# A change to a kernel

A Trainium2 kernel in raw Bass. Each change is traced through the code before it is run; then its result is given, and at the end why.

## The inputs

From the reference program:

~~~python
kernel_name = 'mk_seq_preln_d1_jaxref_r8_515cb0'
~~~

The reference program's inputs, by name, type and shape:

~~~text
L0_attn_x: float32 [8, 512, 256]
L0_attn_Wq: float32 [256, 256]
L0_attn_bq: float32 [256]
L0_attn_Wk: float32 [64, 256]
L0_attn_bk: float32 [64]
L0_attn_Wv: float32 [64, 256]
L0_attn_bv: float32 [64]
L0_attn_Wo: float32 [256, 256]
L0_attn_bo: float32 [256]
L0_ffn_gate_w: float32 [64, 256]
L0_ffn_gu_w: float32 [64, 128, 256]
L0_ffn_dp_w: float32 [64, 256, 64]
L0_ffn_sh_gate_w: float32 [64, 256]
L0_ffn_sh_up_w: float32 [64, 256]
L0_ffn_sh_down_w: float32 [256, 64]
L0_ffn_sh_gate1_w: float32 [1, 256]
~~~

## The kernel

This version passes the check below. Parts that the changes do not touch are left out, as marked.

~~~python
from contextlib import ExitStack
import numpy as np
import concourse.bass as bass
from concourse import mybir
F32 = mybir.dt.float32
F32R = mybir.dt.float32r
BF16 = mybir.dt.bfloat16
I32 = mybir.dt.int32
U32 = mybir.dt.uint32
ALU = mybir.AluOpType
ACT = mybir.ActivationFunctionType
AX = mybir.AxisListType
P = 128
BATCH, SEQ, D = 8, 512, 256
HEADS, KV_HEADS, HEAD_D = 16, 4, 16
KV_D = KV_HEADS * HEAD_D
QK_D = D + KV_D
QKV_D = D + 2 * KV_D
PAIRS_OF_HEADS = HEADS // 2
TILES = SEQ // P
TOKENS = BATCH * SEQ
ALL_TILES = TOKENS // P
KC = D // P
EXPERTS, INNER, TOP = 64, 64, 8
GU = 2 * INNER
SHARED = 2 * INNER + 1
ROUTED = TOKENS * TOP
BLOCKS = ROUTED // P + EXPERTS
ROW = D + 2 * TOP
C_IDX, C_DST = D, D + TOP
EPS = 1e-5
MASKED = -1e30
SKIP = 65536.0
C_IDENT, C_MASK1, C_MASK2, C_TRI, C_PIDX = 0, P, 2 * P, 3 * P, 4 * P
C_COS = 5 * P
C_SIN = C_COS + TILES * 8
C_NSIN = C_SIN + TILES * 8
C_BQKV = C_NSIN + TILES * 8
C_BO = C_BQKV + QKV_D
C_BLK = C_BO + D
C_DSTC = C_BLK + BLOCKS
C_DIGIT = C_DSTC + ALL_TILES * TOP
C_END = C_DIGIT + 4
def held(value):
    return max(value, 0) if isinstance(value, int) else value
def build(nc, x, const, wqkv, wo, wroute, wgu, wdp, wshd, out):
    rows_d = nc.dram_tensor("rows_d", (BLOCKS * P, ROW), F32, kind="Internal").ap()
    res_d = nc.dram_tensor("res_d", (ROUTED, D), F32, kind="Internal").ap()
    x2_d = nc.dram_tensor("x2_d", (TOKENS, D + SHARED), F32, kind="Internal").ap()
    x_v = x.rearrange("b (t p) h -> (b t) p h", p=P)
    x2_v = x2_d.rearrange("(t p) h -> t p h", p=P)
    with ExitStack() as top:
        sem = lambda n: top.enter_context(nc.semaphore(n))
        ksb = lambda n, s, d: top.enter_context(nc.sbuf_tensor(n, s, d))
        cst = ksb("cst", [P, C_END], F32)
        shd_w = ksb("shd_w", [P, D], F32)
        taken = ksb("taken", [EXPERTS, BLOCKS], F32)
        rw_all = ksb("rw_all", [P, ALL_TILES * TOP], F32)
        ident = cst[:, C_IDENT:C_IDENT + P]
        wgu_s = ksb("wgu_s", [P, EXPERTS * KC * GU], F32)
        e_w = sem("weights_in")
        waits_met = sem("waits_met")
        with ExitStack() as ctx:
            sb = lambda n, s, d: ctx.enter_context(nc.sbuf_tensor(n, s, d))
            ps = lambda n, s: ctx.enter_context(nc.psum_tensor(n, s, F32))
# ... lines 66 to 97 left out
            blank = sb("blank", [P, ROW], F32)
# ... lines 99 to 114 left out
            logit = two("logit", [P, TILES, EXPERTS], F32)
            chosen = sb("chosen", [P, TILES, EXPERTS], BF16)
            topv = sb("topv", [P, TILES, TOP], F32)
            topi = sb("topi", [P, TILES, TOP], U32)
            etop = sb("etop", [P, TILES, TOP], F32)
            esum = sb("esum", [P, TILES, 1], F32)
            erec = sb("erec", [P, TILES, 1], F32)
# ... lines 122 to 125 left out
            place = sb("place", [P, TILES, EXPERTS], F32)
            slot_f = sb("slot_f", [P, TILES, TOP], F32)
# ... lines 128 to 153 left out
            BLANKS = 8
            PIECE = BLOCKS // BLANKS
            def blanks_for(b):
                blocks = (b + 1) * SEQ * TOP // P + EXPERTS - 1
                return min(BLANKS, -(-blocks // PIECE))
            UNIT = 5
            SLOTS = PAIRS_OF_HEADS * UNIT
            PRE_AT, PRE_EVERY, PRE_PARTS = 2, 9, 11
            POST_AT, POST_EVERY, POST_PARTS = 11, 7, 8
            SCATTER_AT = 12
            FIRST_EVERY = 5
            def banks(h, par, t):
                first = isinstance(h, int) and h * 2 + par == 0
                return (ps1 if first and t % 2 else psp), (2 if first and t else 1)
# ... lines 168 to 189 left out
            def program(eng, steps):
                for name in ("main", "pre", "post", "route", "scatter", "products"):
                    steps.setdefault(name, lambda *a: None)
                for slot in range(-PRE_AT, FIRST_EVERY * (TILES - 1) + PRE_PARTS):
                    for t in range(TILES):
                        if -PRE_AT <= slot - FIRST_EVERY * t < PRE_PARTS:
                            steps["pre"](0, 0, t, slot - FIRST_EVERY * t)
                half = BATCH // 2
                beat(steps, 0, 0, behind=False, late=False)
                beat(steps, 0, 1, late=False)
                beat(steps, 1, 0)
                with eng.Fori(1, half - 1) as h:
                    beat(steps, h, 1)
                    beat(steps, h + 1, 0)
                beat(steps, half - 1, 1, pre=False)
                beat(steps, half, 0, pre=False, main=False)
                beat(steps, half, 1, pre=False, main=False, behind=False)
            block = ctx.enter_context(nc.Block())
            @block.sync
            def _(sp):
                for t in range(TILES):
                    sp.dma_start(xin[:, t, :], x_v[t]).then_inc(s_x[t], 16)
                sp.dma_start(cst[:], const).then_inc(s_const, 16)
                sp.dma_start(wqkv_s[:], wqkv).then_inc(s_const, 16)
                sp.dma_start(wo_s[:], wo).then_inc(s_late, 16)
                sp.dma_start(wroute_s[:], wroute).then_inc(s_late, 16)
                sp.dma_start(shd_w[0:INNER, :], wshd).then_inc(s_late, 16)
                def pre(h, par, t, k):
                    tile = (h * 2 + par) * TILES + t
                    if k == -PRE_AT and not (isinstance(h, int) and h * 2 + par == 0):
                        sp.wait_ge(s_xn, held(tile - TILES + 1))
                        sp.dma_start(xin[:, t, :], x_v[bass.ds(tile, 1)].rearrange("a p h -> p (a h)")
                                     ).then_inc(s_x[t], 16)
                def post(h, par, t, k):
                    tile = (h * 2 + par) * TILES + t
                    if k == 0:
                        sp.wait_ge(s_xb, held(tile - 1))
                        sp.dma_start(xr[t % 2][:], x_v[bass.ds(tile, 1)].rearrange("a p h -> p (a h)")
                                     ).then_inc(s_xr[t % 2], 16)
                    if k == 7:
                        sp.wait_ge(s_x2, tile + 1)
                        sp.wait_ge(s_pre, tile + 1)
                        sp.dma_start(x2_v[bass.ds(tile, 1)].rearrange("a p h -> p (a h)"), x2[t % 2][:]
                                     ).then_inc(s_x2out[t % 2], 16)
                program(sp, {"pre": pre, "post": post})
                sp.wait_ge(s_x2out[0], 16 * ALL_TILES // 2)
                sp.wait_ge(s_x2out[1], 16 * ALL_TILES // 2)
            @block.gpsimd
            def _(pool):
                pool.memset(blank[:, 0:C_IDX], 0.0)
                pool.memset(blank[:, C_IDX:C_DST], -1.0)
                pool.memset(blank[:, C_DST:ROW], 0.0)
                pool.memset(ones_f[:], 1.0)
                pool.memset(minus_half[:], -0.5)
                pool.memset(col[:], 0.0)
# ... lines 245 to 287 left out
                def route(h, par, k):
                    b = h * 2 + par
                    c = lambda k, n=1: col[:, k:k + n]
                    def chained(ins, step):
                        ins.then_inc(s_pool, 1)
                        pool.wait_ge(s_pool, b * STEPS + step)
                        pool.sem_inc(waits_met)
                    STEPS = 12
                    if k == 0:
                        pool.wait_ge(s_top, 4 * (b + 1))
                        pool.tensor_tensor(etop[:], topv[:], topv[:, :, 0:1].to_broadcast([P, TILES, TOP]),
                                           ALU.subtract).then_inc(s_shift, 1)
                        pool.tensor_copy(pay[par][:, :, C_IDX:C_IDX + TOP], topi[:])
                        pool.tensor_copy(pay[par][:, :, C_DST:C_DST + TOP],
                                         cst[:, bass.ds(C_DSTC + b * (TILES * TOP), TILES * TOP)]
                                         .rearrange("p (t k) -> p t k", k=TOP))
                    if k == 2:
                        pool.wait_ge(s_cnt, b + 1)
                        pool.sem_inc(waits_met)
                        chained(pool.tensor_scalar(c(5), c(4), P / 2 - 0.5, 1.0 / P, ALU.add, ALU.mult), 1)
                        chained(pool.tensor_scalar(c(5), c(5), 2.0 ** 23, None, ALU.add), 2)
# ... lines 309 to 311 left out
                        chained(pool.tensor_scalar(c(13), c(1), c(2), 1.0, ALU.add, ALU.add), 5)
                    if k == 4:
                        pool.wait_ge(s_erec, b + 1)
                        pool.tensor_tensor(rw_all[:, bass.ds(b * (TILES * TOP), TILES * TOP)]
                                           .rearrange("p (t k) -> p t k", k=TOP), etop[:],
                                           erec[:].to_broadcast([P, TILES, TOP]), ALU.mult).then_inc(s_rw, 1)
                    if k == 5:
                        pool.wait_ge(s_base, b + 1)
                        chained(pool.tensor_tensor(c(10), c(8), c(1), ALU.subtract), 6)
                        chained(pool.tensor_tensor(c(14), c(10), c(2), ALU.subtract), 7)
                        pool.tensor_tensor(diag[:], cst[0:EXPERTS, C_IDENT:C_IDENT + EXPERTS].unsqueeze(1)
                                           .to_broadcast([EXPERTS, 3, EXPERTS]),
                                           c(12, 3).unsqueeze(2).to_broadcast([EXPERTS, 3, EXPERTS]),
                                           ALU.mult).then_inc(s_diag, 1)
                        chained(pool.tensor_tensor(c(9), c(8), c(7), ALU.add), 8)
                        chained(pool.tensor_scalar(c(11), c(7), 0.0, c(14), ALU.is_gt, ALU.mult), 9)
# ... lines 328 to 330 left out
                    if k == 11:
                        pool.wait_ge(s_slot, b + 1)
                        pool.sem_inc(waits_met)
                        pool.tensor_scalar(slot_i[par][:], slot_f[:], -1.0, None, ALU.add).then_inc(s_sloti, 1)
                def scatter(h, par, n):
                    b = h * 2 + par
                    if n == 0:
                        pool.wait_ge(s_sloti, b + 1)
                        pool.wait_ge(s_rw, b + 1)
                        pool.sem_inc(waits_met)
                        for piece in range(blanks_for(b) if isinstance(b, int) else BLANKS):
                            pool.wait_ge(s_blank[piece], 16)
                    t, k = divmod(n, TOP)
                    pool.indirect_dma_start(
                        rows_d, bass.IndirectOffsetOnAxis(ap=slot_i[par][:, t, k:k + 1], axis=0),
                        pay[par][:, t, :], None).then_inc(s_scat[par], 16)
# ... lines 347 to 350 left out
            def _(pe):
# ... lines 352 to 389 left out
                def pass1(h, par, p, s):
                    U = (h * 2 + par) * PAIRS_OF_HEADS + p
# ... lines 392 to 411 left out
                def max_up(h, par, p, beside):
                    U = (h * 2 + par) * PAIRS_OF_HEADS + p
# ... lines 414 to 419 left out
                def scoresT(h, par, p, bank, at, kt, ab):
                    n = SEQ - kt * P
                    pe.matmul(ps2[:, bank, at:at + n], kT[par][:, 2 * (p // 2) + ab, kt * P:(kt + 1) * P],
                              qT[par][:, p, kt * P:SEQ], start=True, stop=False)
                    return pe.matmul(ps2[:, bank, at:at + P], ident_b[:], mask2[:], start=False, stop=True)
                def pass2(h, par, p, s):
                    U = (h * 2 + par) * PAIRS_OF_HEADS + p
# ... lines 427 to 531 left out
            def _(act):
# ... lines 533 to 569 left out
                def exps(h, par, p, s):
                    b = h * 2 + par
                    U = b * PAIRS_OF_HEADS + p
# ... lines 573 to 629 left out
            def _(dve):
# ... lines 631 to 704 left out
                def post(h, par, t, k):
# ... lines 706 to 726 left out
                    if k == 4:
# ... lines 728 to 731 left out
                        dve.tensor_scalar(pay[par][:, t, 0:D], x2[u][:, 0:D], mv2[u][:, 0:1], rstd2[u][:],
                                          ALU.subtract, ALU.mult).then_inc(s_x2n, 1)
                    if k == 7:
                        dve.wait_ge(s_pre, tile + 1)
                        dve.wait_ge(s_rw, held(b))
                        dve.sem_inc(waits_met)
                        dve.max(topv[:, t, :], logit[par][:, t, :]).then_inc(s_left, 1)
                        dve.wait_ge(s_left, tile + 1)
                        dve.sem_inc(waits_met)
                        dve.max_index(topi[:, t, :], topv[:, t, :], logit[par][:, t, :])
                        dve.match_replace(left[:, t, :], topv[:, t, :], logit[par][:, t, :], -3e38).then_inc(s_top, 1)
                        dve.wait_ge(s_top, tile + 1)
                        dve.tensor_tensor(chosen[:, t, :], left[:, t, :], logit[par][:, t, :],
                                          ALU.not_equal).then_inc(s_chosen, 1)
                def route(h, par, k):
# ... lines 747 to 769 left out
                    if k == 9:
# ... lines 771 to 778 left out
                        dve.wait_ge(s_pl, 4 * b + 3)
                        dve.tensor_tensor(place[:], place[:], chosen[:], ALU.mult).then_inc(s_pl, 1)
                    if k == 10:
                        dve.wait_ge(s_pl, 4 * b + 4)
                        dve.sem_inc(waits_met)
                        for t in range(TILES):
                            last = dve.max(slot_f[:, t, :], place[:, t, :])
                        last.then_inc(s_slot, 1)
                program(dve, {"pre": pre, "main": main, "post": post, "route": route})
        with ExitStack() as ctx:
            sb = lambda n, s, d: ctx.enter_context(nc.sbuf_tensor(n, s, d))
            ps = lambda n, s: ctx.enter_context(nc.psum_tensor(n, s, F32))
            PAIRS = BLOCKS // 2
            G, R, Y = 16, 4, 12
            wdp_s = sb("wdp_s", [INNER, EXPERTS * D], F32)
            owner = sb("owner", [P, BLOCKS], F32)
            digits = sb("digits", [1, BLOCKS // 4, 4], F32)
            words_f = sb("words_f", [1, BLOCKS // 4], F32)
            words = sb("words", [1, BLOCKS // 4], I32)
            pidx_neg = sb("pidx_neg", [EXPERTS, P], F32)
            xg = sb("xg", [P, G, ROW], F32)
            xT = sb("xT", [P, 2, 2, KC, P], F32)
            inner = sb("inner", [P, 2, 2, INNER], F32)
            innerT = sb("innerT", [INNER, 2, 2, P], F32)
            y = sb("y", [P, Y, D], F32)
            hit = sb("hit", [P, G // R, R, TOP], F32)
            picked = sb("picked", [P, G // R, R], F32)
            dst_i = sb("dst_i", [P, G], I32)
            yk = sb("yk", [P, 2, TOP, D], F32)
            xs = sb("xs", [P, 2, D + SHARED], F32)
            act_s = sb("act_s", [P, 2, INNER], F32)
            half_t = sb("half_t", [P, 2, 1], F32)
            sh = sb("sh", [P, 2, INNER], F32)
            shT = sb("shT", [INNER, 2, P], F32)
            acc = sb("acc", [P, 2, D], F32)
            fin = sb("fin", [P, 2, D], F32)
            psA = ps("psA", [P, 2, SEQ])
            psB = ps("psB", [P, 2, SEQ])
            psD = ps("psD", [P, 2, SEQ])
            psS = ps("psS", [P, SEQ])
            psY = ps("psY", [P, SEQ])
            (e_wdp, e_neg, e_own_ps, e_own, e_words, e_a_ps, e_a, e_b_ps, e_sg, e_in, e_c_ps, e_c, e_d_ps, e_d,
             e_hit, e_hits, e_pick, e_dst, c_half, c_gate, c_sh, c_t_ps, c_t, c_y_ps, c_fin) = [sem(n) for n in (
                 "down_weights_in pidx_negated owner_psum owner_ready words_ready xgT_psum xgT_ready gu_psum silu_ready "
                 "inner_ready innerT_psum innerT_ready down_psum yrow_ready hit_ready hits_ready picked_ready "
                 "dst_ready shared_tanh shared_gate sh_ready shT_psum shT_ready shared_psum fin_ready").split()]
            e_x = [sem(f"xg_in{k}") for k in range(G)]
            e_out = [sem(f"y_out{k}") for k in range(Y)]
            c_in = [sem(f"yk_in{k}") for k in range(2)]
            c_out = [sem(f"fin_out{k}") for k in range(2)]
            c_acc = [sem(f"sum_step{k}") for k in range(2)]
            out_v = out.rearrange("b (t p) h -> (b t) p h", p=P)
            rows_v = rows_d.rearrange("(j p) r -> j p r", p=P)
            res_v = res_d.rearrange("(t p k) h -> t p (k h)", p=P, k=TOP)
            STEPS = PAIRS + 4
            LOADED_BEFORE, SUMMED_AFTER, SUM_STEPS = 20, 9, 4
            def complete(tile):
                return min(BLOCKS, (tile // TILES + 1) * SEQ * TOP // P + EXPERTS - 1)
            def every(tile):
                return 4 if tile // TILES == BATCH - 2 else 8
            def load_turn(tile):
                return complete(tile) + LOADED_BEFORE + every(tile) * (tile % TILES)
            def sum_step(tile):
                return (complete(tile) + every(tile) * (tile % TILES)) // 2 + SUMMED_AFTER
            late_sums = [tile for tile in range(ALL_TILES) if sum_step(tile) + SUM_STEPS >= STEPS]
            def tile_at(step):
                return [(tile, step - sum_step(tile)) for tile in range(ALL_TILES)
                        if tile not in late_sums and 0 <= step - sum_step(tile) <= SUM_STEPS]
            block = ctx.enter_context(nc.Block())
            @block.sync
            def _(sp):
                def load_tile(tile):
                    for n in range(Y):
                        written = (complete(tile) - n + Y - 1) // Y
                        sp.wait_ge(e_out[n], 16 * written)
                    if tile >= 2:
                        sp.wait_ge(c_acc[tile % 2], TOP * (tile // 2))
                        sp.wait_ge(c_sh, tile - 1)
                    sp.dma_start(yk[:, tile % 2].rearrange("p k h -> p (k h)"), res_v[tile]).then_inc(c_in[tile % 2], 16)
                    sp.dma_start(xs[:, tile % 2], x2_v[tile]).then_inc(c_in[tile % 2], 16)
                tile = 0
                for j in range(BLOCKS):
                    if j == 4:
                        sp.dma_start(wdp_s[:], wdp).then_inc(e_wdp, 16)
                    if j >= G:
                        sp.wait_ge(e_a_ps, (j - G) // 2 + 1)
                        sp.wait_ge(e_pick, (j - G) // R + 1)
                    sp.dma_start(xg[:, j % G, :], rows_v[j]).then_inc(e_x[j % G], 16)
                    while tile < ALL_TILES and load_turn(tile) <= j:
                        load_tile(tile)
                        tile += 1
                while tile < ALL_TILES:
                    load_tile(tile)
                    tile += 1
            @block.vector
            def _(dve):
# ... lines 875 to 879 left out
                dve.tensor_tensor(digits[:], owner[0:1, :].rearrange("o (w r) -> o w r", r=4),
                                  cst[0:1, C_DIGIT:C_END].unsqueeze(1).to_broadcast([1, BLOCKS // 4, 4]),
                                  ALU.mult).then_inc(e_words, 1)
                dve.wait_ge(e_words, 1)
                dve.tensor_reduce(words_f[:], digits[:], AX.X, ALU.add).then_inc(e_words, 1)
                dve.wait_ge(e_words, 2)
                dve.tensor_copy(words[:], words_f[:]).then_inc(e_words, 1)
                def pick(q):
                    m, k = q % (G // R), q * R % G
                    for r in range(R):
                        dve.wait_ge(e_x[k + r], 16 * (q * R // G + 1))
                    own = owner[:, q * R:q * R + R].unsqueeze(2).to_broadcast([P, R, TOP])
                    dve.tensor_tensor(hit[:, m], xg[:, k:k + R, C_IDX:C_IDX + TOP], own,
                                      ALU.is_equal).then_inc(e_hit, 1)
                    dve.wait_ge(e_hit, q + 1)
                    dve.tensor_tensor(hit[:, m], xg[:, k:k + R, C_DST:C_DST + TOP], hit[:, m],
                                      ALU.mult).then_inc(e_hits, 1)
                    dve.wait_ge(e_hits, q + 1)
                    dve.tensor_reduce(picked[:, m], hit[:, m], AX.X, ALU.add).then_inc(e_pick, 1)
                def destine(q):
                    k = q * R % G
                    dve.wait_ge(e_pick, q + 1)
                    if q * R >= G:
                        for r in range(R):
                            j = q * R + r - G
                            dve.wait_ge(e_out[j % Y], 16 * (j // Y + 1))
                    dve.tensor_scalar(dst_i[:, k:k + R], picked[:, q % (G // R)], SKIP, None,
                                      ALU.add).then_inc(e_dst, 1)
                def gated(i):
                    dve.wait_ge(e_sg, i + 1)
                    up = psB[:, i % 2, 0:2 * GU].rearrange("p (b u i) -> p b u i", b=2, u=2)[:, :, 1, :]
                    dve.tensor_tensor(inner[:, i % 2], inner[:, i % 2], up, ALU.mult).then_inc(e_in, 1)
                def innerT_copy(i):
                    dve.wait_ge(e_c_ps, i + 1)
                    if i >= 2:
                        dve.wait_ge(e_d_ps, i - 1)
                    dve.tensor_copy(innerT[:, i % 2], psB[0:INNER, i % 2, 2 * GU:2 * GU + 2 * P]
                                    .rearrange("p (b n) -> p b n", b=2)).then_inc(e_c, 1)
                def shared(tile):
                    u = tile % 2
                    dve.wait_ge(c_half, tile + 1)
                    dve.tensor_scalar(half_t[:, u], half_t[:, u], 0.5, 0.5, ALU.mult, ALU.add).then_inc(c_gate, 1)
                    dve.wait_ge(c_gate, tile + 1)
                    if tile >= 2:
                        dve.wait_ge(c_t_ps, tile - 1)
                    dve.scalar_tensor_tensor(out=sh[:, u], in0=act_s[:, u], scalar=half_t[:, u],
                                             in1=xs[:, u, D + INNER + 1:D + SHARED],
                                             op0=ALU.mult, op1=ALU.mult).then_inc(c_sh, 1)
                def add(tile, k):
                    u = tile % 2
                    if k == 0:
                        dve.wait_ge(c_in[u], 32 * (tile // 2 + 1))
                    else:
                        dve.wait_ge(c_acc[u], TOP * (tile // 2) + k)
                    at = tile * TOP + k
                    dve.scalar_tensor_tensor(out=acc[:, u], in0=yk[:, u, k], scalar=rw_all[:, at:at + 1],
                                             in1=xs[:, u, 0:D] if k == 0 else acc[:, u],
                                             op0=ALU.mult, op1=ALU.add).then_inc(c_acc[u], 1)
                def finish(tile):
                    u = tile % 2
                    dve.wait_ge(c_acc[u], TOP * (tile // 2 + 1))
                    dve.wait_ge(c_y_ps, tile + 1)
                    if tile >= 2:
                        dve.wait_ge(c_out[u], 16 * (tile // 2))
                    dve.tensor_tensor(fin[:, u], psY[:, 0:D], acc[:, u], ALU.add).then_inc(c_fin, 1)
                pick(0)
                destine(0)
                for i in range(STEPS):
                    if 0 <= i - 1 < PAIRS:
                        gated(i - 1)
                    if 0 <= i - 2 < PAIRS:
                        innerT_copy(i - 2)
                    if i % 2 == 1 and (i + 1) * 2 < BLOCKS:
                        pick((i + 1) // 2)
                        destine((i + 1) // 2)
                    for tile, s in tile_at(i):
                        if s == 0:
                            shared(tile)
# ... lines 958 to 968 left out
            def _(act):
# ... lines 970 to 979 left out
                    act.activation(inner[:, i % 2], gate, ACT.Silu).then_inc(e_sg, 1)
                def y_copy(i):
                    act.wait_ge(e_d_ps, i + 1)
                    for j in (2 * i, 2 * i + 1):
                        if j >= Y:
                            act.wait_ge(e_out[j % Y], 16 * (j // Y))
                    act.copy(y[:, 2 * i % Y:2 * i % Y + 2, :].rearrange("p b h -> p (b h)"), psD[:, i % 2, :]).then_inc(e_d, 1)
                def shared(tile):
                    u = tile % 2
                    act.wait_ge(c_in[u], 32 * (tile // 2 + 1))
                    if tile >= 2:
                        act.wait_ge(c_sh, tile - 1)
                    act.activation(act_s[:, u], xs[:, u, D:D + INNER], ACT.Silu)
                    act.activation(half_t[:, u], xs[:, u, D + INNER:D + INNER + 1], ACT.Tanh, scale=0.5).then_inc(c_half, 1)
                def shT_copy(tile):
                    u = tile % 2
                    act.wait_ge(c_t_ps, tile + 1)
                    if tile >= 2:
                        act.wait_ge(c_y_ps, tile - 1)
                    act.copy(shT[:, u], psS[0:INNER, 0:P]).then_inc(c_t, 1)
                def store(tile):
                    act.wait_ge(c_fin, tile + 1)
                    act.dma_start(out_v[tile], fin[:, tile % 2, :]).then_inc(c_out[tile % 2], 16)
                stored = 0
                for i in range(STEPS):
                    if i < PAIRS:
# ... lines 1006 to 1024 left out
                while stored < ALL_TILES:
                    store(stored)
                    stored += 1
                for k in range(2):
                    act.wait_ge(c_out[k], 16 * ALL_TILES // 2)
            @block.tensor
            def _(pe):
                pe.wait_ge(e_neg, 1)
                pe.matmul(psA[:, 0, 0:BLOCKS], pidx_neg[:], taken[:], start=True, stop=True).then_inc(e_own_ps, 1)
                pe.wait_ge(e_words, 3)
                pe.wait_ge(e_w, 16 * 2 * TILES)
# ... lines 1036 to 1046 left out
                def turn_x(i):
                    if i >= 2:
                        pe.wait_ge(e_a, i - 1)
                    for b in range(2):
                        j = 2 * i + b
                        pe.wait_ge(e_x[j % G], 16 * (j // G + 1))
                        for c in range(KC):
                            last = pe.transpose(psA[:, i % 2, (b * KC + c) * P:(b * KC + c + 1) * P],
                                                xg[:, j % G, c * P:(c + 1) * P], ident)
                    last.then_inc(e_a_ps, 1)
                def gate_up(i):
                    pe.wait_ge(e_a, i + 1)
                    if i >= 2:
                        pe.wait_ge(e_c, i - 1)
                    for b in range(2):
                        off = offsets[2 * i + b]
                        for c in range(KC):
                            last = pe.matmul(psB[:, i % 2, b * GU:(b + 1) * GU], xT[:, i % 2, b, c, :],
                                             wgu_s[:, bass.ds(off + c * GU, GU)], start=(c == 0), stop=(c == KC - 1))
                    last.then_inc(e_b_ps, 1)
# ... lines 1067 to 1088 left out
                def down_shared(tile):
                    pe.wait_ge(c_t, tile + 1)
                    if tile >= 1:
                        pe.wait_ge(c_fin, tile)
                    pe.matmul(psY[:, 0:D], shT[:, tile % 2, :], shd_w[0:INNER, :], start=True, stop=True).then_inc(c_y_ps, 1)
# ... lines 1094 to 1111 left out
                    down_shared(tile)
            @block.gpsimd
            def _(pool):
                for j in range(BLOCKS):
                    if j % R == 0:
                        pool.wait_ge(e_dst, j // R + 1)
                    if j % 2 == 0:
                        pool.wait_ge(e_d, j // 2 + 1)
                    pool.indirect_dma_start(
                        res_d, bass.IndirectOffsetOnAxis(ap=dst_i[:, j % G:j % G + 1], axis=0), y[:, j % Y, :], None,
                        bounds_check=ROUTED - 1, oob_is_err=False).then_inc(e_out[j % Y], 16)
                for n in range(Y):
                    pool.wait_ge(e_out[n], 16 * ((BLOCKS - n + Y - 1) // Y))
def constants():
    c = np.zeros((P, C_END), np.float32)
    p = np.arange(P)
    c[:, C_IDENT:C_IDENT + P] = np.eye(P)
    c[:, C_MASK1:C_MASK1 + P] = np.where(p[None, :] > p[:, None], MASKED, 0.0)
    c[:, C_MASK2:C_MASK2 + P] = np.where(p[:, None] > p[None, :], MASKED, 0.0)
    c[:, C_TRI:C_TRI + P] = p[:, None] < p[None, :]
    c[:, C_PIDX:C_PIDX + P] = p[:, None]
    i = np.arange(1, HEAD_D // 2 + 1, dtype=np.float32)
    thetas = np.float32(10000.0) ** (np.float32(-2.0) * (i - np.float32(1.0)) / np.float32(HEAD_D))
    ang = np.arange(1, SEQ + 1, dtype=np.float32)[:, None] * thetas.astype(np.float32)
    for at, table in ((C_COS, np.cos(ang)), (C_SIN, np.sin(ang)), (C_NSIN, -np.sin(ang))):
        c[:, at:at + TILES * 8] = table.astype(np.float32).reshape(TILES, P, 8).transpose(1, 0, 2).reshape(P, -1)
    c[:, C_BLK:C_BLK + BLOCKS] = P * np.arange(BLOCKS)
    token = np.arange(ALL_TILES)[None, :, None] * P + p[:, None, None]
    c[:, C_DIGIT:C_END] = float(EXPERTS) ** np.arange(4)
    c[:, C_DSTC:C_DIGIT] = (token * TOP + np.arange(TOP) - SKIP).reshape(P, -1)
    return c
def kernel(**inputs):
    import concourse.bacc as _bacc
    from concourse.bass_utils import run_bass_kernel_spmd as _run
    a = {k.replace("L0_", ""): np.asarray(v) for k, v in inputs.items()}
    def rows(w):
        return np.ascontiguousarray(w.T.reshape(KC, P, -1).transpose(1, 0, 2))
    const = constants()
    const[:, C_BQKV:C_BQKV + QKV_D] = np.concatenate([a["attn_bq"], a["attn_bk"], a["attn_bv"]])[None, :]
    const[:, C_BO:C_BO + D] = a["attn_bo"][None, :]
    arrays = {
        "x_in": a["attn_x"],
        "const_in_d": const,
        "wqkv_in": rows(np.concatenate([a["attn_Wq"], a["attn_Wk"], a["attn_Wv"]])),
        "wo_in": rows(a["attn_Wo"]),
        "wroute_in": rows(np.concatenate([a["ffn_gate_w"], a["ffn_sh_gate_w"], a["ffn_sh_gate1_w"],
                                          a["ffn_sh_up_w"]])),
        "wgu_in": np.ascontiguousarray(
            a["ffn_gu_w"].reshape(EXPERTS, GU, KC, P).transpose(3, 0, 2, 1).reshape(P, -1)),
        "wdp_in": np.ascontiguousarray(a["ffn_dp_w"].transpose(2, 0, 1).reshape(INNER, -1)),
        "wshd_in": np.ascontiguousarray(a["ffn_sh_down_w"].T),
    }
    nc = _bacc.Bacc("TRN2", target_bir_lowering=False, num_devices=1)
    args = []
    for name, v in arrays.items():
        arrays[name] = np.ascontiguousarray(v)
        args.append(nc.dram_tensor(name, v.shape, mybir.dt.from_np(v.dtype), kind="ExternalInput").ap())
    args.append(nc.dram_tensor("out_d", (BATCH, SEQ, D), F32, kind="ExternalOutput").ap())
    build(nc, *args)
    r = _run(nc, [arrays], core_ids=[0])
    return r.results[0]["out_d"]
~~~

## The check

Each version is built for the chip and then run in the instruction-level simulator with its race detector on. The run must end, and the outputs must be finite and agree with the reference within bounds. A version can fail by a data race, a semaphore race, a deadlock, NaN or inf, wrong values, a read of memory that it has not written, or a refusal by the build. The simulator fills memory that was never written with NaN and refuses most reads of bytes that still belong to an earlier tile.

## Change 1, to the kernel above

~~~diff
--- before.py
+++ after.py
@@ -6,7 +6,6 @@
 F32R = mybir.dt.float32r
 BF16 = mybir.dt.bfloat16
 I32 = mybir.dt.int32
-U32 = mybir.dt.uint32
 ALU = mybir.AluOpType
 ACT = mybir.ActivationFunctionType
 AX = mybir.AxisListType
@@ -26,11 +25,9 @@
 SHARED = 2 * INNER + 1
 ROUTED = TOKENS * TOP
 BLOCKS = ROUTED // P + EXPERTS
-ROW = D + 2 * TOP
-C_IDX, C_DST = D, D + TOP
+ROW = D
 EPS = 1e-5
 MASKED = -1e30
-SKIP = 65536.0
 C_IDENT, C_MASK1, C_MASK2, C_TRI, C_PIDX = 0, P, 2 * P, 3 * P, 4 * P
 C_COS = 5 * P
 C_SIN = C_COS + TILES * 8
@@ -38,14 +35,13 @@
 C_BQKV = C_NSIN + TILES * 8
 C_BO = C_BQKV + QKV_D
 C_BLK = C_BO + D
-C_DSTC = C_BLK + BLOCKS
-C_DIGIT = C_DSTC + ALL_TILES * TOP
+C_DIGIT = C_BLK + BLOCKS
 C_END = C_DIGIT + 4
 def held(value):
     return max(value, 0) if isinstance(value, int) else value
 def build(nc, x, const, wqkv, wo, wroute, wgu, wdp, wshd, out):
     rows_d = nc.dram_tensor("rows_d", (BLOCKS * P, ROW), F32, kind="Internal").ap()
-    res_d = nc.dram_tensor("res_d", (ROUTED, D), F32, kind="Internal").ap()
+    y_d = nc.dram_tensor("y_d", (BLOCKS * P, D), F32, kind="Internal").ap()
     x2_d = nc.dram_tensor("x2_d", (TOKENS, D + SHARED), F32, kind="Internal").ap()
     x_v = x.rearrange("b (t p) h -> (b t) p h", p=P)
     x2_v = x2_d.rearrange("(t p) h -> t p h", p=P)
@@ -55,6 +51,7 @@
         cst = ksb("cst", [P, C_END], F32)
         shd_w = ksb("shd_w", [P, D], F32)
         taken = ksb("taken", [EXPERTS, BLOCKS], F32)
+        slot_all = ksb("slot_all", [P, ALL_TILES * TOP], I32)
         rw_all = ksb("rw_all", [P, ALL_TILES * TOP], F32)
         ident = cst[:, C_IDENT:C_IDENT + P]
         wgu_s = ksb("wgu_s", [P, EXPERTS * KC * GU], F32)
@@ -115,7 +112,6 @@
             logit = two("logit", [P, TILES, EXPERTS], F32)
             chosen = sb("chosen", [P, TILES, EXPERTS], BF16)
             topv = sb("topv", [P, TILES, TOP], F32)
-            topi = sb("topi", [P, TILES, TOP], U32)
             etop = sb("etop", [P, TILES, TOP], F32)
             esum = sb("esum", [P, TILES, 1], F32)
             erec = sb("erec", [P, TILES, 1], F32)
@@ -236,9 +232,7 @@
                 sp.wait_ge(s_x2out[1], 16 * ALL_TILES // 2)
             @block.gpsimd
             def _(pool):
-                pool.memset(blank[:, 0:C_IDX], 0.0)
-                pool.memset(blank[:, C_IDX:C_DST], -1.0)
-                pool.memset(blank[:, C_DST:ROW], 0.0)
+                pool.memset(blank[:], 0.0)
                 pool.memset(ones_f[:], 1.0)
                 pool.memset(minus_half[:], -0.5)
                 pool.memset(col[:], 0.0)
@@ -297,10 +291,6 @@
                         pool.wait_ge(s_top, 4 * (b + 1))
                         pool.tensor_tensor(etop[:], topv[:], topv[:, :, 0:1].to_broadcast([P, TILES, TOP]),
                                            ALU.subtract).then_inc(s_shift, 1)
-                        pool.tensor_copy(pay[par][:, :, C_IDX:C_IDX + TOP], topi[:])
-                        pool.tensor_copy(pay[par][:, :, C_DST:C_DST + TOP],
-                                         cst[:, bass.ds(C_DSTC + b * (TILES * TOP), TILES * TOP)]
-                                         .rearrange("p (t k) -> p t k", k=TOP))
                     if k == 2:
                         pool.wait_ge(s_cnt, b + 1)
                         pool.sem_inc(waits_met)
@@ -332,6 +322,9 @@
                         pool.wait_ge(s_slot, b + 1)
                         pool.sem_inc(waits_met)
                         pool.tensor_scalar(slot_i[par][:], slot_f[:], -1.0, None, ALU.add).then_inc(s_sloti, 1)
+                        pool.wait_ge(s_sloti, b + 1)
+                        pool.tensor_copy(slot_all[:, bass.ds(b * (TILES * TOP), TILES * TOP)]
+                                         .rearrange("p (t k) -> p t k", k=TOP), slot_i[par][:])
                 def scatter(h, par, n):
                     b = h * 2 + par
                     if n == 0:
@@ -738,7 +731,6 @@
                         dve.max(topv[:, t, :], logit[par][:, t, :]).then_inc(s_left, 1)
                         dve.wait_ge(s_left, tile + 1)
                         dve.sem_inc(waits_met)
-                        dve.max_index(topi[:, t, :], topv[:, t, :], logit[par][:, t, :])
                         dve.match_replace(left[:, t, :], topv[:, t, :], logit[par][:, t, :], -3e38).then_inc(s_top, 1)
                         dve.wait_ge(s_top, tile + 1)
                         dve.tensor_tensor(chosen[:, t, :], left[:, t, :], logit[par][:, t, :],
@@ -789,57 +781,50 @@
             sb = lambda n, s, d: ctx.enter_context(nc.sbuf_tensor(n, s, d))
             ps = lambda n, s: ctx.enter_context(nc.psum_tensor(n, s, F32))
             PAIRS = BLOCKS // 2
-            G, R, Y = 16, 4, 12
+            G, Y, K = 8, 4, 3
             wdp_s = sb("wdp_s", [INNER, EXPERTS * D], F32)
             owner = sb("owner", [P, BLOCKS], F32)
             digits = sb("digits", [1, BLOCKS // 4, 4], F32)
             words_f = sb("words_f", [1, BLOCKS // 4], F32)
             words = sb("words", [1, BLOCKS // 4], I32)
             pidx_neg = sb("pidx_neg", [EXPERTS, P], F32)
-            xg = sb("xg", [P, G, ROW], F32)
+            xg = sb("xg", [P, G, 2, D], F32)
             xT = sb("xT", [P, 2, 2, KC, P], F32)
             inner = sb("inner", [P, 2, 2, INNER], F32)
             innerT = sb("innerT", [INNER, 2, 2, P], F32)
-            y = sb("y", [P, Y, D], F32)
-            hit = sb("hit", [P, G // R, R, TOP], F32)
-            picked = sb("picked", [P, G // R, R], F32)
-            dst_i = sb("dst_i", [P, G], I32)
-            yk = sb("yk", [P, 2, TOP, D], F32)
+            y = sb("y", [P, Y, 2, D], F32)
+            yk = sb("yk", [P, K, TOP, D], F32)
             xs = sb("xs", [P, 2, D + SHARED], F32)
             act_s = sb("act_s", [P, 2, INNER], F32)
             half_t = sb("half_t", [P, 2, 1], F32)
             sh = sb("sh", [P, 2, INNER], F32)
             shT = sb("shT", [INNER, 2, P], F32)
-            acc = sb("acc", [P, 2, D], F32)
-            fin = sb("fin", [P, 2, D], F32)
+            acc = sb("acc", [P, K, D], F32)
             psA = ps("psA", [P, 2, SEQ])
             psB = ps("psB", [P, 2, SEQ])
             psD = ps("psD", [P, 2, SEQ])
             psS = ps("psS", [P, SEQ])
             psY = ps("psY", [P, SEQ])
             (e_wdp, e_neg, e_own_ps, e_own, e_words, e_a_ps, e_a, e_b_ps, e_sg, e_in, e_c_ps, e_c, e_d_ps, e_d,
-             e_hit, e_hits, e_pick, e_dst, c_half, c_gate, c_sh, c_t_ps, c_t, c_y_ps, c_fin) = [sem(n) for n in (
+             c_half, c_gate, c_sh, c_t_ps, c_t, c_y_ps, c_fin) = [sem(n) for n in (
                  "down_weights_in pidx_negated owner_psum owner_ready words_ready xgT_psum xgT_ready gu_psum silu_ready "
-                 "inner_ready innerT_psum innerT_ready down_psum yrow_ready hit_ready hits_ready picked_ready "
-                 "dst_ready shared_tanh shared_gate sh_ready shT_psum shT_ready shared_psum fin_ready").split()]
+                 "inner_ready innerT_psum innerT_ready down_psum yrow_ready "
+                 "shared_tanh shared_gate sh_ready shT_psum shT_ready shared_psum fin_ready").split()]
             e_x = [sem(f"xg_in{k}") for k in range(G)]
             e_out = [sem(f"y_out{k}") for k in range(Y)]
-            c_in = [sem(f"yk_in{k}") for k in range(2)]
-            c_out = [sem(f"fin_out{k}") for k in range(2)]
-            c_acc = [sem(f"sum_step{k}") for k in range(2)]
+            c_in = [sem(f"yk_in{k}") for k in range(K)]
+            c_xs = [sem(f"xs_in{k}") for k in range(2)]
+            c_out = [sem(f"acc_out{k}") for k in range(K)]
+            c_acc = [sem(f"sum_step{k}") for k in range(K)]
             out_v = out.rearrange("b (t p) h -> (b t) p h", p=P)
-            rows_v = rows_d.rearrange("(j p) r -> j p r", p=P)
-            res_v = res_d.rearrange("(t p k) h -> t p (k h)", p=P, k=TOP)
+            rows_v = rows_d.rearrange("(i b p) r -> i p b r", p=P, b=2)
+            y_v = y_d.rearrange("(i b p) h -> i p b h", p=P, b=2)
             STEPS = PAIRS + 4
-            LOADED_BEFORE, SUMMED_AFTER, SUM_STEPS = 20, 9, 4
+            FIRST_SUM, SUM_STEPS = 61, 4
             def complete(tile):
                 return min(BLOCKS, (tile // TILES + 1) * SEQ * TOP // P + EXPERTS - 1)
-            def every(tile):
-                return 4 if tile // TILES == BATCH - 2 else 8
-            def load_turn(tile):
-                return complete(tile) + LOADED_BEFORE + every(tile) * (tile % TILES)
             def sum_step(tile):
-                return (complete(tile) + every(tile) * (tile % TILES)) // 2 + SUMMED_AFTER
+                return FIRST_SUM + SUM_STEPS * tile
             late_sums = [tile for tile in range(ALL_TILES) if sum_step(tile) + SUM_STEPS >= STEPS]
             def tile_at(step):
                 return [(tile, step - sum_step(tile)) for tile in range(ALL_TILES)
@@ -848,23 +833,25 @@
             @block.sync
             def _(sp):
                 def load_tile(tile):
-                    for n in range(Y):
-                        written = (complete(tile) - n + Y - 1) // Y
-                        sp.wait_ge(e_out[n], 16 * written)
                     if tile >= 2:
-                        sp.wait_ge(c_acc[tile % 2], TOP * (tile // 2))
+                        sp.wait_ge(c_acc[(tile - 2) % K], TOP * ((tile - 2) // K) + 1)
                         sp.wait_ge(c_sh, tile - 1)
-                    sp.dma_start(yk[:, tile % 2].rearrange("p k h -> p (k h)"), res_v[tile]).then_inc(c_in[tile % 2], 16)
-                    sp.dma_start(xs[:, tile % 2], x2_v[tile]).then_inc(c_in[tile % 2], 16)
+                    sp.dma_start(xs[:, tile % 2], x2_v[tile]).then_inc(c_xs[tile % 2], 16)
+                def store(i):
+                    sp.wait_ge(e_d, i + 1)
+                    sp.dma_start(y_v[i], y[:, i % Y]).then_inc(e_out[i % Y], 16)
+                AHEAD = G + 4
                 tile = 0
-                for j in range(BLOCKS):
-                    if j == 4:
+                for i in range(PAIRS + AHEAD):
+                    if i == 2:
                         sp.dma_start(wdp_s[:], wdp).then_inc(e_wdp, 16)
-                    if j >= G:
-                        sp.wait_ge(e_a_ps, (j - G) // 2 + 1)
-                        sp.wait_ge(e_pick, (j - G) // R + 1)
-                    sp.dma_start(xg[:, j % G, :], rows_v[j]).then_inc(e_x[j % G], 16)
-                    while tile < ALL_TILES and load_turn(tile) <= j:
+                    if i < PAIRS:
+                        if i >= G:
+                            sp.wait_ge(e_a_ps, i - G + 1)
+                        sp.dma_start(xg[:, i % G], rows_v[i]).then_inc(e_x[i % G], 16)
+                    if i >= AHEAD:
+                        store(i - AHEAD)
+                    while tile < ALL_TILES and sum_step(tile) + 2 <= i - AHEAD:
                         load_tile(tile)
                         tile += 1
                 while tile < ALL_TILES:
@@ -884,27 +871,6 @@
                 dve.tensor_reduce(words_f[:], digits[:], AX.X, ALU.add).then_inc(e_words, 1)
                 dve.wait_ge(e_words, 2)
                 dve.tensor_copy(words[:], words_f[:]).then_inc(e_words, 1)
-                def pick(q):
-                    m, k = q % (G // R), q * R % G
-                    for r in range(R):
-                        dve.wait_ge(e_x[k + r], 16 * (q * R // G + 1))
-                    own = owner[:, q * R:q * R + R].unsqueeze(2).to_broadcast([P, R, TOP])
-                    dve.tensor_tensor(hit[:, m], xg[:, k:k + R, C_IDX:C_IDX + TOP], own,
-                                      ALU.is_equal).then_inc(e_hit, 1)
-                    dve.wait_ge(e_hit, q + 1)
-                    dve.tensor_tensor(hit[:, m], xg[:, k:k + R, C_DST:C_DST + TOP], hit[:, m],
-                                      ALU.mult).then_inc(e_hits, 1)
-                    dve.wait_ge(e_hits, q + 1)
-                    dve.tensor_reduce(picked[:, m], hit[:, m], AX.X, ALU.add).then_inc(e_pick, 1)
-                def destine(q):
-                    k = q * R % G
-                    dve.wait_ge(e_pick, q + 1)
-                    if q * R >= G:
-                        for r in range(R):
-                            j = q * R + r - G
-                            dve.wait_ge(e_out[j % Y], 16 * (j // Y + 1))
-                    dve.tensor_scalar(dst_i[:, k:k + R], picked[:, q % (G // R)], SKIP, None,
-                                      ALU.add).then_inc(e_dst, 1)
                 def gated(i):
                     dve.wait_ge(e_sg, i + 1)
                     up = psB[:, i % 2, 0:2 * GU].rearrange("p (b u i) -> p b u i", b=2, u=2)[:, :, 1, :]
@@ -926,32 +892,28 @@
                                              in1=xs[:, u, D + INNER + 1:D + SHARED],
                                              op0=ALU.mult, op1=ALU.mult).then_inc(c_sh, 1)
                 def add(tile, k):
-                    u = tile % 2
+                    u, s = tile % K, tile % 2
                     if k == 0:
-                        dve.wait_ge(c_in[u], 32 * (tile // 2 + 1))
+                        dve.wait_ge(c_in[u], 16 * TOP * (tile // K + 1))
+                        dve.wait_ge(c_xs[s], 16 * (tile // 2 + 1))
+                        if tile >= K:
+                            dve.wait_ge(c_out[u], 16 * (tile // K))
                     else:
-                        dve.wait_ge(c_acc[u], TOP * (tile // 2) + k)
+                        dve.wait_ge(c_acc[u], TOP * (tile // K) + k)
                     at = tile * TOP + k
                     dve.scalar_tensor_tensor(out=acc[:, u], in0=yk[:, u, k], scalar=rw_all[:, at:at + 1],
-                                             in1=xs[:, u, 0:D] if k == 0 else acc[:, u],
+                                             in1=xs[:, s, 0:D] if k == 0 else acc[:, u],
                                              op0=ALU.mult, op1=ALU.add).then_inc(c_acc[u], 1)
                 def finish(tile):
-                    u = tile % 2
-                    dve.wait_ge(c_acc[u], TOP * (tile // 2 + 1))
+                    u = tile % K
+                    dve.wait_ge(c_acc[u], TOP * (tile // K + 1))
                     dve.wait_ge(c_y_ps, tile + 1)
-                    if tile >= 2:
-                        dve.wait_ge(c_out[u], 16 * (tile // 2))
-                    dve.tensor_tensor(fin[:, u], psY[:, 0:D], acc[:, u], ALU.add).then_inc(c_fin, 1)
-                pick(0)
-                destine(0)
+                    dve.tensor_tensor(acc[:, u], psY[:, 0:D], acc[:, u], ALU.add).then_inc(c_fin, 1)
                 for i in range(STEPS):
                     if 0 <= i - 1 < PAIRS:
                         gated(i - 1)
                     if 0 <= i - 2 < PAIRS:
                         innerT_copy(i - 2)
-                    if i % 2 == 1 and (i + 1) * 2 < BLOCKS:
-                        pick((i + 1) // 2)
-                        destine((i + 1) // 2)
                     for tile, s in tile_at(i):
                         if s == 0:
                             shared(tile)
@@ -980,13 +942,12 @@
                     act.activation(inner[:, i % 2], gate, ACT.Silu).then_inc(e_sg, 1)
                 def y_copy(i):
                     act.wait_ge(e_d_ps, i + 1)
-                    for j in (2 * i, 2 * i + 1):
-                        if j >= Y:
-                            act.wait_ge(e_out[j % Y], 16 * (j // Y))
-                    act.copy(y[:, 2 * i % Y:2 * i % Y + 2, :].rearrange("p b h -> p (b h)"), psD[:, i % 2, :]).then_inc(e_d, 1)
+                    if i >= Y:
+                        act.wait_ge(e_out[i % Y], 16 * (i // Y))
+                    act.copy(y[:, i % Y].rearrange("p b h -> p (b h)"), psD[:, i % 2, :]).then_inc(e_d, 1)
                 def shared(tile):
                     u = tile % 2
-                    act.wait_ge(c_in[u], 32 * (tile // 2 + 1))
+                    act.wait_ge(c_xs[u], 16 * (tile // 2 + 1))
                     if tile >= 2:
                         act.wait_ge(c_sh, tile - 1)
                     act.activation(act_s[:, u], xs[:, u, D:D + INNER], ACT.Silu)
@@ -999,7 +960,7 @@
                     act.copy(shT[:, u], psS[0:INNER, 0:P]).then_inc(c_t, 1)
                 def store(tile):
                     act.wait_ge(c_fin, tile + 1)
-                    act.dma_start(out_v[tile], fin[:, tile % 2, :]).then_inc(c_out[tile % 2], 16)
+                    act.dma_start(out_v[tile], acc[:, tile % K, :]).then_inc(c_out[tile % K], 16)
                 stored = 0
                 for i in range(STEPS):
                     if i < PAIRS:
@@ -1025,8 +986,8 @@
                 while stored < ALL_TILES:
                     store(stored)
                     stored += 1
-                for k in range(2):
-                    act.wait_ge(c_out[k], 16 * ALL_TILES // 2)
+                for k in range(K):
+                    act.wait_ge(c_out[k], 16 * ((ALL_TILES - k + K - 1) // K))
             @block.tensor
             def _(pe):
                 pe.wait_ge(e_neg, 1)
@@ -1047,12 +1008,11 @@
                 def turn_x(i):
                     if i >= 2:
                         pe.wait_ge(e_a, i - 1)
+                    pe.wait_ge(e_x[i % G], 16 * (i // G + 1))
                     for b in range(2):
-                        j = 2 * i + b
-                        pe.wait_ge(e_x[j % G], 16 * (j // G + 1))
                         for c in range(KC):
                             last = pe.transpose(psA[:, i % 2, (b * KC + c) * P:(b * KC + c + 1) * P],
-                                                xg[:, j % G, c * P:(c + 1) * P], ident)
+                                                xg[:, i % G, b, c * P:(c + 1) * P], ident)
                     last.then_inc(e_a_ps, 1)
                 def gate_up(i):
                     pe.wait_ge(e_a, i + 1)
@@ -1112,16 +1072,18 @@
                     down_shared(tile)
             @block.gpsimd
             def _(pool):
-                for j in range(BLOCKS):
-                    if j % R == 0:
-                        pool.wait_ge(e_dst, j // R + 1)
-                    if j % 2 == 0:
-                        pool.wait_ge(e_d, j // 2 + 1)
-                    pool.indirect_dma_start(
-                        res_d, bass.IndirectOffsetOnAxis(ap=dst_i[:, j % G:j % G + 1], axis=0), y[:, j % Y, :], None,
-                        bounds_check=ROUTED - 1, oob_is_err=False).then_inc(e_out[j % Y], 16)
-                for n in range(Y):
-                    pool.wait_ge(e_out[n], 16 * ((BLOCKS - n + Y - 1) // Y))
+                for tile in range(ALL_TILES):
+                    u = tile % K
+                    if tile % TILES == 0:
+                        for n in range(Y):
+                            pool.wait_ge(e_out[n], 16 * ((-(-complete(tile) // 2) - n + Y - 1) // Y))
+                    if tile >= K:
+                        pool.wait_ge(c_acc[u], TOP * (tile // K))
+                    for k in range(TOP):
+                        at = tile * TOP + k
+                        pool.indirect_dma_start(
+                            yk[:, u, k, :], None, y_d[0:complete(tile) * P, :],
+                            bass.IndirectOffsetOnAxis(ap=slot_all[:, at:at + 1], axis=0)).then_inc(c_in[u], 16)
 def constants():
     c = np.zeros((P, C_END), np.float32)
     p = np.arange(P)
@@ -1136,9 +1098,7 @@
     for at, table in ((C_COS, np.cos(ang)), (C_SIN, np.sin(ang)), (C_NSIN, -np.sin(ang))):
         c[:, at:at + TILES * 8] = table.astype(np.float32).reshape(TILES, P, 8).transpose(1, 0, 2).reshape(P, -1)
     c[:, C_BLK:C_BLK + BLOCKS] = P * np.arange(BLOCKS)
-    token = np.arange(ALL_TILES)[None, :, None] * P + p[:, None, None]
     c[:, C_DIGIT:C_END] = float(EXPERTS) ** np.arange(4)
-    c[:, C_DSTC:C_DIGIT] = (token * TOP + np.arange(TOP) - SKIP).reshape(P, -1)
     return c
 def kernel(**inputs):
     import concourse.bacc as _bacc
~~~

### Trace

1. The diff, in order.
- Constants: `U32`, `C_IDX/C_DST`, `SKIP` and `C_DSTC` go. `ROW` becomes 256, so `rows_d` and `blank` narrow; without `C_DSTC`, `cst` narrows too.
- `res_d` becomes `y_d`, [BLOCKS*P, D]. `slot_all` [P, 256] I32 is new.
- Phase 1: `topi`, `max_index` and two `pay` copies go. The `blank` memset becomes one. `route` k == 11 gains a wait and a `tensor_copy` into `slot_all`.
- Phase 2: `xg` holds 8 pairs, `y` holds 4 pairs, `yk` and `acc` hold K = 3 tiles, and `fin` goes. `c_xs` is new, and `c_in`, `c_out`, `c_acc` are sized K.
- The schedule becomes `FIRST_SUM + SUM_STEPS * tile`.
- SP: loads pairs, stores `y` 12 turns behind, and loads `xs`.
- DVE: `pick` and `destine` go, `add` and `finish` change. ACT: `y_copy`, `shared`, `store` change. PE: `turn_x` changes.
- Pool: scatter by `dst_i` becomes a gather from `y_d` by `slot_all`.

2. Numbers. TOKENS = 4096, ALL_TILES = 32, BLOCKS = 256 + 64 = 320, PAIRS = 160, STEPS = 164. `complete` gives 95, 127, ..., 319. `sum_step` gives 61 for tile 0, 65 for tile 1 and 157 for tile 24. Tile 25 gives 161 and 161 + 4 >= 164, so tiles 25 to 31 are late.

3. Does phase 2 still fit? Kept: `cst` 1700*4 = 6800, `shd_w` 1024, `taken` 1280, `slot_all` 1024, `rw_all` 1024, `wgu_s` 65536, together 76688. Then `wdp_s` 65536 (142224); `owner` 1280, `digits` 1280, words 640, `pidx_neg` 512 (145936); `xg` 16384, `xT` 4096 (166416); `inner` 1024, `innerT` 2048 (169488); `y` 8192, `yk` 24576 (202256); `xs` 3080, `act_s` 512, `half_t` 8, `sh` 512, `shT` 1024, `acc` 3072 (210464). The Trainium skill's SBUF page leaves about 208 KiB. The sum is about 2,400 bytes below that.

4. Is `slot_all` written before use? `pool.wait_ge(s_sloti, b + 1)` holds the copy until `slot_i[par]` is complete, and both sides are I32. All 8 batches copy 32 columns each, which fills 256. The gathers are in the next block. The copy carries no increment of its own, and the order across the two blocks rests on the block boundary, as for `rw_all` and `taken`; no page states the boundary's mechanism, so this stays a small uncertainty.

5. Does anything still need the removed routing data? `topi` had only the removed reader. `match_replace` still carries `s_top`, and `topv` still has the `s_rw` wait. `pay` columns 0:D cover the new row.

6. Can a gather meet a `y` store in DRAM? For tile 0, `-(-95 // 2)` = 48 pairs, and each `e_out[n]` must reach 16*12. The source `y_d[0:95*128]` ends inside pair 47, which is waited for; pair 48 starts at row 96*128. For the last batch 160 pairs give 40 stores per semaphore, exactly what is issued. Store i + 4 needs `y_copy(i + 4)`, which waits for store i, so one store per semaphore is in flight. Disjoint and ordered.

7. Slot reuse in the sums. A gather for tile 3 waits `c_acc[0] >= 8`, all adds of tile 0. `add(3, 0)` waits `c_in[0] >= 256`, two rounds of 8 gathers of 16 each, and `c_out[0] >= 16` before `acc[:, 0]` is overwritten. `xs` for tile 2 waits `c_acc[0] >= 1` and `c_sh >= 1`, the readers of tile 0. These orderings hold, provided the waits are reached.

8. Is the new place of the `xs` load reachable in time? The SP loop does, per turn: the `xg` load, then `if i >= AHEAD: store(i - AHEAD)`, then `while tile < ALL_TILES and sum_step(tile) + 2 <= i - AHEAD: load_tile(tile)`. AHEAD = 8 + 4 = 12. For tile 0 the test is 63 <= i - 12, so i = 75. In turn 75 `store(63)` comes first and executes `sp.wait_ge(e_d, 64)`. So the `xs` load of tile 0 is issued only after `y_copy(63)` has completed.

9. When is tile 0's `xs` needed? DVE at step i runs `gated(i - 1)`, `innerT_copy(i - 2)`, then `for tile, s in tile_at(i): if s == 0: shared(tile)`. At step 61, s = 61 - 61 = 0, so `shared(0)` executes `dve.wait_ge(c_half, 1)`. `c_half` is incremented only in ACT's `shared(0)`, behind `act.wait_ge(c_xs[0], 16)`. `c_xs` is incremented only in `load_tile`. So DVE stands at step 61 until SP finishes `store(63)`.

10. Could `y_copy(63)` finish with DVE standing there? Before that point DVE has done `gated(0..60)` and `innerT_copy(0..59)`, so `e_c` = 60. On PE, `gate_up(62)` has `pe.wait_ge(e_c, i - 1)`, which is 61, so it cannot pass; that needs `innerT_copy(60)`, in DVE's step 62. PE therefore never runs the gate-up of pair 62 or 63. `y_copy(63)` waits `e_d_ps >= 64`, the 64th down product, which is made from pair 63's `inner`; `gated(63)` is in DVE's step 64 and `innerT_copy(63)` in step 65. The body of `down` and the order of the PE and ACT loops are left out, but the printed `gate_up` wait already blocks pair 62, and a product of pair 63 before that would have no data.

11. Does any other path issue the load? The trailing `while tile < ALL_TILES: load_tile(tile)` runs only after the SP loop, which contains `store(63)`. Pool issues only gathers into `yk`. Nothing else touches `c_xs`. So the cycle is closed: SP waits for `e_d` 64, ACT and PE wait on DVE, DVE waits on `c_half`, ACT waits on `c_xs[0]`, and that is SP's next instruction but one. The old placement issued tile 0's load in the turn of block 115, with `e_a_ps` needed only at 50 and the sum at step 56, so it had no such tie to a later `e_d`.

12. Remaining places. `turn_x` waits `e_x[i % 8] >= 16 * (i // 8 + 1)`, and the reload waits `e_a_ps >= i - 7`; both match. `finish` reads `psY` and `acc` and writes `acc` after `c_acc`, one PSUM input. `c_out` at the end counts 11, 11 and 10, right for 32 tiles over 3.

13. Weighing. Steps 3 to 7 and 12 give no certain fault; the boundary of step 4 is a small uncertainty. Steps 8 to 11 give a cycle that no timing can avoid: `xs` of tile 0 is issued after pair 63's output, while DVE needs it at step 61, before pair 60's transpose copy. The forecast is a hang in phase 2, with nothing expected to fail before it.

Verdict before the run: it deadlocks (chance of passing: 4 in 100).

### Result

The version deadlocked.

~~~text
DeadlockException: Deadlock detected!
simulate(): machine quiescent with 11 timeline(s) still parked — deadlock:
  Core 0: DVE waits for ACT, ACT waits for SP, SP waits for PE, PE waits for DVE.
  The program has branches, so an instruction said to be still to come may never run.
  Core 0: DVE is stuck at I-11844 (TensorScalarPtr, kernel.py:887): shared_tanh (Sem203) is 0 and must be >= 1. ACT I-13710 (Activation, kernel.py:954) would add 1, but comes 1 instruction after I-13709, where ACT is stuck; 31 more instructions would add to it.
  Core 0: ACT is stuck at I-13709 (Activation, kernel.py:953): xs_in0 (Sem225) is 0 and must be >= 16. SP I-11080 (DMACopy, kernel.py:839) would add 16, but comes 10 instructions after I-11061, where SP is stuck; 15 more instructions would add to it.
  Core 0: SP is stuck at I-11061 (DMACopy, kernel.py:851): xgT_psum (Sem194) is 63 and must be >= 64. PE I-18118 (Matmult, kernel.py:1014) would add 1, but comes 5 instructions after I-18112, where PE is stuck; 96 more instructions woul
~~~

## Trying a fix

Steps 8 to 11 found it: shared_tanh 0 is DVE's wait, xs_in0 0 ACT's. SP parks earlier than step 8 said, at turn 71's `xg` load: xgT_psum 63, 64 needed; PE's line is cut off. The repair must load `xs` without `- AHEAD`.

~~~diff
--- before.py
+++ after.py
@@ -852,5 +852,5 @@
                     if i >= AHEAD:
                         store(i - AHEAD)
-                    while tile < ALL_TILES and sum_step(tile) + 2 <= i - AHEAD:
+                    while tile < ALL_TILES and sum_step(tile) + 2 <= i:
                         load_tile(tile)
                         tile += 1
~~~

Tile 0 now loads in turn 63, after `e_a_ps` 56 and `store(51)`, which DVE at step 61 does not hold back. Tile t, up to tile 26, loads in turn 63 + 4t; its waits on tile t - 2 likely clear by DVE step 54 + 4t, which needs only earlier loads and stores. Tile 27, in turn 171, follows `store(159)`. No space or count changes. The left-out ACT schedule of output stores and the boundary behind `slot_all` remain risks. Chance of passing: 85 in 100.

The patched version gave wrong values.

~~~text
output 0 (8, 512, 256): relative error 7.373e-01 (under 2e-2 is asked for); farthest at (5, 405, 183): -32.877342224121094 for 9.041601181030273
~~~

### A second try, on top of the first

The deadlock is gone; another fault that it hid shows. The farthest value lies in tile 23, row 21 of it. Index k names two orders. `dve.max(slot_f[:, t, :], place[:, t, :])` sorts a token's slots by `place`, while `topv`, `etop` and `rw_all` follow the logits. The old kernel matched `topi` to `owner` and sent each result to its k. The change removed that match, so `add` multiplies the result at the k-th largest slot by the weight of the k-th largest logit; step 5 missed this. The repair has to put both in one order. `slot_f` is the place: for each k the expert whose logit equals `topv` is found and its `place` summed out, in `left`, likely idle then. Scatter and gather share `slot_i`, so both stay consistent.

~~~diff
--- before.py
+++ after.py
@@ -320,5 +320,5 @@
                         chained(pool.tensor_copy(c(1), c(6)), 12)
                     if k == 11:
-                        pool.wait_ge(s_slot, b + 1)
+                        pool.wait_ge(s_slot, 2 * TOP * (b + 1))
                         pool.sem_inc(waits_met)
                         pool.tensor_scalar(slot_i[par][:], slot_f[:], -1.0, None, ALU.add).then_inc(s_sloti, 1)
@@ -774,7 +774,15 @@
                         dve.wait_ge(s_pl, 4 * b + 4)
                         dve.sem_inc(waits_met)
-                        for t in range(TILES):
-                            last = dve.max(slot_f[:, t, :], place[:, t, :])
-                        last.then_inc(s_slot, 1)
+                        for k8 in range(TOP):
+                            dve.wait_ge(s_slot, 2 * TOP * b + 2 * k8)
+                            dve.sem_inc(waits_met)
+                            for t in range(TILES):
+                                last = dve.scalar_tensor_tensor(out=left[:, t, :], in0=logit[par][:, t, :],
+                                                                scalar=topv[:, t, k8:k8 + 1], in1=place[:, t, :],
+                                                                op0=ALU.is_equal, op1=ALU.mult)
+                            last.then_inc(s_slot, 1)
+                            dve.wait_ge(s_slot, 2 * TOP * b + 2 * k8 + 1)
+                            dve.sem_inc(waits_met)
+                            dve.tensor_reduce(slot_f[:, :, k8], left[:], AX.X, ALU.add).then_inc(s_slot, 1)
                 program(dve, {"pre": pre, "main": main, "post": post, "route": route})
         with ExitStack() as ctx:
~~~

Each k now pairs one expert's slot and weight; the sum has one nonzero term unless two logits tie. `s_slot` gains 16 per batch, which Pool's wait counts. No tile or semaphore is added. The risks rest on left-out lines: `left` being fp32, `topv` and `left` staying untouched until route step 10 ends, and the writer of `logit` coming later. The slot constants make that order likely, so a pass is expected. Chance of passing: 77 in 100.

The patched version passed the check.

The run of the first try shows the deadlock cured, the last that slots and weights agree; the patched version was not run on a chip. "must load `xs` without `- AHEAD`" is too strong: a small enough offset would do. Step 8 placed the load and not SP's stop; it was step 11 that put the stop at `e_d` 64. The gather reads `slot_all`, a copy of `slot_i`. The free use of `left`, and `topv` and `logit` keeping their values until route step 10 ends, rest on left-out lines; only the pass supports them. Equal logits among the chosen would add two places and give a wrong slot, a limit that the second try brings; the change is kept.

## Why change 1 failed

The first rule is the code's own: an in-order queue must not issue a load behind waits that need the load's consumer to move past the point where it waits for that load. Before the change the load's turn was counted in blocks loaded, and the waits before it did not need the sum's step. The cycle is in the semaphores, so a chip would hang too.

The second rule: arrays that share an index must share its order. Before the change each row carried its token's expert indices and destinations, so the order of the scattered slots did not matter. The gather takes the slot's position itself as k, and no semaphore can mend a wrong pairing.

The trace in hindsight. Steps 8 to 10 decided the first result: the `xs` load in turn 75, DVE held at step 61.

Step 11 is false in "SP waits for `e_d` 64": SP stopped earlier, in turn 71, on `e_a_ps`. Its "SP's next instruction but one" is also false: the load was 10 instructions on. Its "ACT and PE wait on DVE" holds for PE alone: by the message ACT waits for SP.

Step 13 is false in "Steps 3 to 7 and 12 give no certain fault". The values were wrong once the hang was gone, and the patched version passed with the slots in logit order. Step 5 asked who read `topi`, not what order its removal left.

The patched version passed with step 4's copy unchanged, which does not establish the mechanism of the block boundary. Step 10 leaned partly on the unprinted `down`, and said so.

To carry over. When a load moves to a new turn of an in-order queue, compute that turn and list every wait before it, buffer-reuse waits included; then check that the load's consumer, standing still, does not block any of them. When a lookup is removed, check that the arrays it joined share one order or are joined in another way.
